# A change to a kernel

A Trainium2 kernel in raw Bass for eight cores. Each change is traced through the code before it is run; then its result is given, and at the end why.

## The inputs

From the reference program:

~~~python
kernel_name = 'mk_sandwich_d1_jaxref_2048_863d0d'
def setup_inputs(seed: int = 0):
    np.random.seed(seed)
    _w = jnp.asarray
    def _L0_attn_setup():
        import jax, jax.numpy as jnp
        import numpy as np
        BATCH, SEQ, D_MODEL, N_HEADS, D_HEAD = (2, 2048, 2048, 16, 128)
        ATTN_SCALE = np.sqrt(D_HEAD).astype(np.float32)
        IGNORE = jnp.float32(-100000.0)
        key = jax.random.key(seed)
        ks = jax.random.split(key, 5)
        init = 1.0 / np.sqrt(D_MODEL)
        return {'x': jax.random.normal(ks[0], (BATCH, SEQ, D_MODEL), jnp.float32), 'W_Q': jax.random.normal(ks[1], (N_HEADS, D_MODEL, D_HEAD), jnp.float32) * init, 'W_K': jax.random.normal(ks[2], (N_HEADS, D_MODEL, D_HEAD), jnp.float32) * init, 'W_V': jax.random.normal(ks[3], (N_HEADS, D_MODEL, D_HEAD), jnp.float32) * init, 'W_O': jax.random.normal(ks[4], (N_HEADS, D_HEAD, D_MODEL), jnp.float32) * init, 'b_Q': jnp.zeros((N_HEADS, D_HEAD), jnp.float32), 'b_K': jnp.zeros((N_HEADS, D_HEAD), jnp.float32), 'b_V': jnp.zeros((N_HEADS, D_HEAD), jnp.float32), 'b_O': jnp.zeros((D_MODEL,), jnp.float32)}
    _L0_attn_in = _L0_attn_setup()
    def _L0_ffn_setup():
        import jax, jax.numpy as jnp
        import numpy as np
        def binarize_weight(w):
            alpha = jnp.mean(jnp.abs(w), axis=tuple(range(1, w.ndim)), keepdims=True)
            bw = jnp.where(w >= 0, 1.0, -1.0) * alpha
            return jax.lax.stop_gradient(bw - w) + w
        key = jax.random.key(seed)
        k1, k2, k3 = jax.random.split(key, 3)
        in_features, out_features = (2048, 2048)
        x = jax.random.normal(k1, (8, 2048, in_features), dtype=jnp.float32)
        std = np.sqrt(2.0 / out_features).astype(np.float32)
        weight = jax.random.normal(k2, (out_features, in_features), dtype=jnp.float32) * std
        bias = jax.random.normal(k3, (out_features,), dtype=jnp.float32) * 0.01
        return {'x': x, 'weight': weight, 'bias': bias}
    _L0_ffn_in = _L0_ffn_setup()
    _d = {
        "L0_attn_x": _L0_attn_in["x"],
        "L0_attn_W_Q": _L0_attn_in["W_Q"],
        "L0_attn_W_K": _L0_attn_in["W_K"],
        "L0_attn_W_V": _L0_attn_in["W_V"],
        "L0_attn_W_O": _L0_attn_in["W_O"],
        "L0_attn_b_Q": _L0_attn_in["b_Q"],
        "L0_attn_b_K": _L0_attn_in["b_K"],
        "L0_attn_b_V": _L0_attn_in["b_V"],
        "L0_attn_b_O": _L0_attn_in["b_O"],
        "L0_ffn_weight": _L0_ffn_in["weight"],
        "L0_ffn_bias": _L0_ffn_in["bias"],
    }
    _x0 = _d["L0_attn_x"]
    _d["L0_attn_x"] = jax.random.normal(jax.random.fold_in(jax.random.key(seed), 1), (8, 2048, 2048), dtype=_x0.dtype)
    del _x0
    return _d
~~~

## The kernel

This version passes the check below. Parts that the changes do not touch are left out, as marked.

~~~python
import math
import numpy as np
import ml_dtypes
import concourse.bass as bass
import concourse.mybir as mybir
from concourse.bass_utils import run_bass_kernel_spmd
F32 = mybir.dt.float32
BF16 = mybir.dt.bfloat16
F8 = mybir.dt.float8e4
AF = mybir.ActivationFunctionType
ALU = mybir.AluOpType
AX = mybir.AxisListType
BF = ml_dtypes.bfloat16
SEQ = 2048
DM = 2048
H = 16
NCH = 16
NT = 16
NG = 4
NPAIR = H // 2
STEPS = 40
NPT = 12
VW = 130
C_ATTN = 1.0 / math.sqrt(128.0)
GBASE = (0, 4, 12, 24)
SIGN_AT = (5, 9, 13, 17, 25, 29, 33, 37)
def place(n):
    h, k = divmod(n, STEPS)
    g = 3 if k >= 24 else 2 if k >= 12 else 1 if k >= 4 else 0
    return h, g, k - GBASE[g]
def fill_groups(h):
    if h == H - 1:
        return [("VB", i) for i in range(4, 16)] + [("P", i) for i in range(4)]
    kn = [("K", i) for i in range(2 if h == 0 else 0, 4)]
    kn += [("Q", 0), ("Q", 1), ("NK", 0), ("Q", 2), ("Q", 3)]
    first = 8 * (h % 2)
    if h == H - 2:
        kn += [("VB", 0), ("VB", 1), ("NQ", 0), ("VB", 2), ("VB", 3)]
    elif h // 2 + 1 < NPAIR:
        v = "VA" if h >= H - 4 else "V"
        kn += [(v, first + i) for i in range(2)] + [("NQ", 0)] + [(v, first + i) for i in range(2, 8)]
    if h == 11:
        kn += [("AL", i) for i in range(4)]
    return kn
COST = {"K": (16, 1.0), "Q": (16, 1.0), "V": (16, 0.5), "VA": (16, 0.26), "VB": (16, 0.26), "NK": (1, 1.5),
        "NQ": (1, 1.5), "AL": (1, 4.0), "P": (16, 1.0)}
def fill_pace(h):
    groups = fill_groups(h)
    split = len(groups)
    if h == H - 1:
        split = 12
# ... lines 52 to 68 left out
SEQ_C = [("P", 1)]
# ... lines 70 to 72 left out
def build_program():
    nc = bass.Bass("TRN2", target_bir_lowering=False)
    x_h = nc.dram_tensor("x", [SEQ, DM], F32, kind="ExternalInput")
    wq_h = nc.dram_tensor("wq", [H, 128, NCH * 128], F32, kind="ExternalInput")
    wk_h = nc.dram_tensor("wk", [H, 128, NCH * 128], F32, kind="ExternalInput")
    wv_h = nc.dram_tensor("wv", [NPAIR, 128, NCH * 256], F32, kind="ExternalInput")
    wo_h = nc.dram_tensor("wo", [H, 128, DM], F32, kind="ExternalInput")
    bqk_h = nc.dram_tensor("bqk", [128, 2 * H], F32, kind="ExternalInput")
    bv_h = nc.dram_tensor("bv", [NPAIR, 256], F32, kind="ExternalInput")
    bo_h = nc.dram_tensor("bo", [DM], F32, kind="ExternalInput")
    fwt_h = nc.dram_tensor("fwt", [DM, DM], F32, kind="ExternalInput")
    fb_h = nc.dram_tensor("fb", [DM], F32, kind="ExternalInput")
    eye_h = nc.dram_tensor("eye", [128, 128], BF16, kind="ExternalInput")
    tri_h = nc.dram_tensor("tri", [128, 128], BF16, kind="ExternalInput")
    onem_h = nc.dram_tensor("onem", [128, 128], BF16, kind="ExternalInput")
    mean_h = nc.dram_tensor("meanw", [128, 128], F32, kind="ExternalInput")
    small_h = nc.dram_tensor("small", [128, 3], F32, kind="ExternalInput")
    out_h = nc.dram_tensor("out", [SEQ, DM], F32, kind="ExternalOutput")
    zs_h = nc.dram_tensor("zs", [SEQ, DM], BF16)
    sg_h = nc.dram_tensor("sg", [NCH, 128, DM], F8)
    R1 = nc.alloc_sbuf_tensor("r1", [128, NCH * SEQ], BF16)
    lnT = R1.rearrange("p (c s) -> p c s", c=NCH)
    R2 = nc.alloc_sbuf_tensor("r2", [128, H * DM], BF16)
    r2f = R2.bitcast(F32)
    xa = [r2f[:, i * DM:(i + 1) * DM] for i in range(4)]
    ln1bf = [R2[:, b:b + DM] for b in (16384, 18432, 28672, 30720)]
    wk0, wq0, wv0 = R2[:, 20480:22528], R2[:, 22528:24576], R2[:, 24576:28672]
    fwst = [r2f[:, i * DM:(i + 1) * DM] for i in range(2)]
    sgn = [R2.bitcast(F8)[:, 16384 + i * DM:16384 + (i + 1) * DM] for i in range(2)]
    bw = R1.bitcast(F8)[:, 0:NCH * DM].rearrange("p (c n) -> p c n", c=NCH)
    r1f = R1.bitcast(F32)
    aacc = r2f[:, 6144:8192]
    WS = nc.alloc_sbuf_tensor("ws", [128, 37504], BF16)
# ... lines 106 to 111 left out
    P = [WS[:, 24704 + i * 512:24704 + (i + 1) * 512] for i in range(NPT)]
# ... lines 113 to 117 left out
    xin = [wsf[:, 0:2048], wsf[:, 2048:4096], r1f[:, 12288:14336], r1f[:, 14336:16384]]
    zT = [WS[:, 8192:10240], WS[:, 10240:12288]]
    s1 = wsf[:, 8192:10240]
    s2 = [wsf[:, 10272:12320], wsf[:, 12352:14400]]
    ln3T = [R1[:, 16384 + i * DM:16384 + (i + 1) * DM] for i in range(2)]
    ln3 = [R1[:, 20480 + i * DM:20480 + (i + 1) * DM] for i in range(2)]
    fbbc, bobc = WS[:, 30848:32896], WS[:, 34944:36992]
    albc = nc.alloc_sbuf_tensor("albc", [128, DM], BF16)
    eye = nc.alloc_sbuf_tensor("eye_sb", [128, 128], BF16)
    tri = nc.alloc_sbuf_tensor("tri_sb", [128, 128], BF16)
    onem = nc.alloc_sbuf_tensor("onem_sb", [128, 128], BF16)
    meanw = nc.alloc_sbuf_tensor("mean_sb", [128, 128], F32)
    bqk = nc.alloc_sbuf_tensor("bqk_sb", [128, 2 * H], F32)
    small = nc.alloc_sbuf_tensor("small_sb", [128, 3], F32)
    eps, tiny, lnc = (small[:, i:i + 1] for i in range(3))
    st6 = [nc.alloc_sbuf_tensor(f"st6_{i}", [128, 24], F32) for i in range(3)]
    mv2 = [nc.alloc_sbuf_tensor(f"mv2_{i}", [128, 2], F32) for i in range(3)]
    rstd = [nc.alloc_sbuf_tensor(f"rstd_{i}", [128, 1], F32) for i in range(3)]
    warm = nc.alloc_sbuf_tensor("warm", [128, 2], F32)
    corr = nc.alloc_sbuf_tensor("corr", [128, 6], F32)
    red = nc.alloc_sbuf_tensor("red", [128, 2], F32)
    gat = nc.alloc_sbuf_tensor("gat", [128, 8], F32)
    mxb = nc.alloc_sbuf_tensor("mxb", [128, 2], F32)
    lgb = nc.alloc_sbuf_tensor("lgb", [128, 4], F32)
    mneg = [nc.alloc_sbuf_tensor(f"mneg_{i}", [128, 1], F32) for i in range(2)]
    rz = [nc.alloc_sbuf_tensor(f"rz_{i}", [128, 2], F32) for i in range(2)]
    sc = [nc.alloc_psum_tensor(f"sc{i}", [128, 512], F32) for i in range(3)]
    zb = [nc.alloc_psum_tensor(f"zb{i}", [128, 512], F32) for i in range(3)]
    fb = [nc.alloc_psum_tensor(f"fb{i}", [128, 512], F32) for i in range(2)]
# ... lines 147 to 149 left out
    ringA = [sc[0], sc[1], fb[0], fb[1]]
    sem = nc.alloc_semaphore
    s_const, s_eye, s_x = sem("const"), sem("eye"), [sem(f"x{i}") for i in range(4)]
    s_x0, s_small, s_warm = sem("x0_left"), sem("small"), sem("warm")
    a_apc = sem("a_apc")
    s_wst, a_cast = [sem(f"wst{i}") for i in range(4)], sem("a_cast")
    s_wk, s_wq, s_wv, s_bv = sem("wk"), sem("wq"), sem("wv"), [sem("bv0"), sem("bv1")]
    s_one = sem("ones")
    s_zw = [sem("zw0"), sem("zw1"), sem("zw2")]
    s_fw, s_sw = [sem("fw0"), sem("fw1")], [sem("sw0"), sem("sw1")]
    s_wo, s_bw = sem("wo"), [sem(f"bw{i}") for i in range(4)]
    s_bo, s_fbb = sem("bo"), sem("fbb")
    s_zt, s_lt = [sem("zt0"), sem("zt1")], [sem("lt0"), sem("lt1")]
    s_xc, s_out = [sem(f"xc{i}") for i in range(4)], [sem("out0"), sem("out1")]
    a_aggr, a_rstd, a_app, a_tr, a_ev = (sem(n) for n in ("a_aggr", "a_rstd", "a_app", "a_tr", "a_ev"))
    k_mm, q_mm, v_mm, nk_mm, nq_mm, al_mm = (sem(n) for n in ("k_mm", "q_mm", "v_mm", "nk_mm", "nq_mm", "al_mm"))
    k_ev, q_ev, v_ev, nk_rd, nq_rd, al_ev = (sem(n) for n in ("k_ev", "q_ev", "v_ev", "nk_rd", "nq_rd", "al_ev"))
    k_sq, q_sq, m_mx, m_neg = sem("k_sq"), sem("q_sq"), sem("m_mx"), sem("m_neg")
    t_sc, t_exp, t_msk, t_av, t_zev = (sem(n) for n in ("t_sc", "t_exp", "t_msk", "t_av", "t_zev"))
    f_abs, f_sgn = sem("f_abs"), sem("f_sgn")
    p_mm, p_ev, p_aggr, p_r2, p_x2, p_ag3, p_r3, p_ln3 = (
        sem(n) for n in ("p_mm", "p_ev", "p_aggr", "p_r2", "p_x2", "p_ag3", "p_r3", "p_ln3"))
    o_mm, o_ev, o_ag4, o_r4, o_cor, o_x3 = (
        sem(n) for n in ("o_mm", "o_ev", "o_ag4", "o_r4", "o_cor", "o_x3"))
    o_cor2, o_fb, o_add = sem("o_cor2"), sem("o_fb"), sem("o_add")
    def freed(h, kind, i):
        return {"K": (k_ev, 4 * (h + 1) + i + 1), "Q": (q_ev, 4 * (h + 1) + i + 1),
                "NK": (nk_rd, h + 2), "NQ": (nq_rd, h + 2),
                "V": (v_ev, 16 * (h // 2 + 1) + i + 1), "AL": (al_ev, i + 1),
                "VA": (v_ev, 16 * (NPAIR - 1) + i + 1), "VB": (v_ev, 16 * NPAIR + i + 1), "P": (p_ev, i + 1),
                "FK": (k_ev, 4 + i + 1)}[kind]
    def msk_done(n):
        h, g, j = place(n)
        return 16 * h + j + 1
# ... lines 184 to 193 left out
    bank_of, before = {}, {}
# ... lines 195 to 201 left out
    bank_c, before_c = {}, {}
    ring_c = [sc[1], sc[2], zb[2], sc[0], zb[0], zb[1], bank_of[(H - 1, "P", 2)], bank_of[(H - 1, "P", 3)]]
    first_c = [(t_exp, H * STEPS - 2), (t_exp, H * STEPS - 1), (t_zev, 8 * H - 2), (t_exp, H * STEPS),
               (t_zev, 8 * H - 1), (t_zev, 8 * H), (p_ev, 3), (p_ev, 4)]
    groups_c = [(kind, i, s) for kind, i in SEQ_C for s in range(4)]
    for m, (kind, i, s) in enumerate(groups_c):
        bank_c[(kind, i, s)] = ring_c[m % 8]
        if m < 8:
            before_c[(kind, i, s)] = first_c[m]
        else:
            pk, pi, ps = groups_c[m - 8]
            before_c[(kind, i, s)] = (p_ev if pk == "P" else o_ev, 4 * pi + ps + 1)
    for s in range(4):
        bank_c[("P", 0, s)] = bank_of[(H - 1, "P", s)]
    def tensor(e):
        def transposes_a(t):
            for half in range(2):
                e.wait_ge((a_app, a_apc)[half], t + 1)
                if t > 1:
                    e.wait_ge(a_ev, 2 * (t - 2) + half + 1)
                for c in range(8):
                    cc = half * 8 + c
                    ins = e.transpose(ta[2 * (t % 2) + half][:, c * 128:(c + 1) * 128],
                                      ln1bf[t % 4][:, cc * 128:(cc + 1) * 128], eye[:])
                ins.then_inc(a_tr, 1)
        def group(kind, i, bank, wk, wq, wv, sq):
            if kind == "K" or kind == "Q" or kind == "FK":
                w = wq if kind == "Q" else wk
                for c in range(NCH):
                    ins = e.matmul(bank[:], w[:, c * 128:(c + 1) * 128], lnT[:, c, i * 512:(i + 1) * 512],
                                   start=(c == 0), stop=(c == NCH - 1))
                    if c == NCH - 1:
                        ins.then_inc(q_mm if kind == "Q" else k_mm, 1)
                    yield
            elif kind == "V":
                for c in range(NCH):
                    ins = e.matmul(bank[:, 0:256], lnT[:, c, i * 128:(i + 1) * 128], wv[:, c * 256:(c + 1) * 256],
                                   start=(c == 0), stop=(c == NCH - 1))
                    if c == NCH - 1:
                        ins.then_inc(v_mm, 1)
                    yield
            elif kind == "VA" or kind == "VB":
                half = 0 if kind == "VA" else 128
                for c in range(NCH):
                    ins = e.matmul(bank[:, 0:128], lnT[:, c, i * 128:(i + 1) * 128],
                                   wv[:, c * 256 + half:c * 256 + half + 128], start=(c == 0), stop=(c == NCH - 1))
                    if c == NCH - 1:
                        ins.then_inc(v_mm, 1)
                    yield
            elif kind == "P":
                for c in range(NCH):
                    ins = e.matmul(bank[:], zT[0][:, c * 128:(c + 1) * 128],
                                   R2[:, c * DM + i * 512:c * DM + (i + 1) * 512], start=(c == 0), stop=(c == NCH - 1))
                    if c == NCH - 1:
                        ins.then_inc(p_mm, 1)
                    yield
            elif kind == "AL":
                e.matmul(bank[:], meanw[:], aacc[:, i * 512:(i + 1) * 512], start=True, stop=True).then_inc(al_mm, 1)
                yield
            else:
                for j in range(4):
                    ins = e.matmul(bank[32 * j:32 * j + 32, :], onem[:, 0:32], sq[:, j * 512:(j + 1) * 512],
                                   start=True, stop=True)
                ins.then_inc(nk_mm if kind == "NK" else nq_mm, 1)
                yield
        def filler():
            for h in range(H):
                for kind, i in fill_groups(h):
# ... lines 270 to 285 left out
                    if kind == "AL":
                        e.wait_ge(f_abs, 4 * NCH)
                    yield from group(kind, i, bank_of[(h, kind, i)], wk1, wq1, wv1, sqb)
        def score(n):
            h, g, j = place(n)
            if n >= 3:
                e.wait_ge(t_exp, n - 2)
            if g == 0 and j == 0:
                e.wait_ge(k_ev, 4 * h + 4)
                e.wait_ge(q_ev, 4 * h + 4)
                if h == 0:
                    e.wait_ge(nq_rd, 1)
            c0 = max(0, j - 4 * g) * 128
            e.matmul(sc[n % 3][:, c0:512], kT[h % 2][:, j * 128:(j + 1) * 128],
                     qT[h % 2][:, g * 512 + c0:(g + 1) * 512], start=True, stop=True).then_inc(t_sc, 1)
        def weigh(n):
            h, g, j = place(n)
# ... lines 303 to 313 left out
            for r in range(r0, 4):
# ... lines 315 to 317 left out
                ins = e.matmul(zb[u % 3][:, (r % 2) * VW:(r % 2) * VW + 129], P[n % NPT][:, r * 128:(r + 1) * 128],
                               V2[(h // 2) % 2][:, j, h % 2, 0:129],
                               start=(j == 0 and r % 2 == 0), stop=(j == 4 * g + r), skip_group_check=True)
            ins.then_inc(t_av, 1)
        e.wait_ge(s_eye, 16)
        for kind, i in order_a:
# ... lines 324 to 365 left out
        def proj(i, s):
            if s == 0:
                e.wait_ge(s_zt[i % 2], 16 * (i // 2 + 1))
            sem_b, v = before_c[("P", i, s)]
            e.wait_ge(sem_b, v)
            for hh in range(H):
                ins = e.matmul(bank_c[("P", i, s)][:], zT[i % 2][:, hh * 128:(hh + 1) * 128],
                               R2[:, hh * DM + s * 512:hh * DM + (s + 1) * 512], start=(hh == 0), stop=(hh == H - 1))
            ins.then_inc(p_mm, 1)
        def ffn(i, s):
            if s == 0:
                e.wait_ge(s_lt[i % 2], 16 * (i // 2 + 1))
            sem_b, v = before_c[("F", i, s)]
            e.wait_ge(sem_b, v)
            for c in range(NCH):
                if i == 0 and s == 0 and c % 4 == 0:
                    e.wait_ge(s_bw[c // 4], 64)
                ins = e.matmul(bank_c[("F", i, s)][:], ln3T[i % 2][:, c * 128:(c + 1) * 128],
                               bw[:, c, s * 512:(s + 1) * 512], start=(c == 0), stop=(c == NCH - 1))
            ins.then_inc(o_mm, 1)
        for kind, i in SEQ_C:
            for s in range(4):
                if kind == "P":
                    proj(i, s)
                else:
                    ffn(i, s)
    def vector(e):
        def stats(src, par):
            for g in range(4):
                e.bn_stats(st6[par][:, 6 * g:6 * g + 6], src[:, 512 * g:512 * (g + 1)])
            e.drain()
            return e.bn_aggr(mv2[par][:], st6[par][:])
        def v_evac(pair, t, bank):
            e.wait_ge(v_mm, 16 * pair + t + 1)
            if t == 0:
                e.wait_ge(s_bv[pair % 2], 16 * (pair // 2 + 1))
                if pair >= 2:
                    e.wait_ge(t_av, (2 * pair - 2) * STEPS)
            e.tensor_tensor(V2[pair % 2][:, t, :, 0:128], bank[:, 0:256].rearrange("p (h e) -> p h e", h=2),
                            bvbc[pair % 2].rearrange("p (h e) -> p h e", h=2), ALU.add).then_inc(v_ev, 1)
        def v_evac_half(t, hh, bank):
            e.wait_ge(v_mm, 16 * (NPAIR - 1 + hh) + t + 1)
            if t == 0 and hh == 0:
                e.wait_ge(s_bv[1], 16 * (NPAIR // 2))
                e.wait_ge(t_av, (H - 4) * STEPS)
            e.tensor_tensor(V2[1][:, t, hh, 0:128], bank[:, 0:128], bvbc[1][:, hh * 128:(hh + 1) * 128],
                            ALU.add).then_inc(v_ev, 1)
        def square(h, which):
            if which == 0:
                e.wait_ge(k_ev, 4 * h + 4)
                if h > 0:
                    e.wait_ge(nq_mm, h)
                e.tensor_mul(sqb, kT[h % 2], kT[h % 2]).then_inc(k_sq, 1)
            else:
                e.wait_ge(q_ev, 4 * h + 4)
                if h > 0:
                    e.wait_ge(nk_mm, h + 1)
                e.tensor_mul(sqb if h > 0 else sqa, qT[h % 2], qT[h % 2]).then_inc(q_sq, 1)
        def norm_max(h, which, bank):
            e.wait_ge(nk_mm if which == 0 else nq_mm, h + 1)
            e.reduce_max(red[:, which:which + 1], bank[:], AX.X).then_inc(nk_rd if which == 0 else nq_rd, 1)
            if which == 1:
                e.wait_ge(nq_rd, h + 1)
# ... lines 429 to 435 left out
                for j in range(1, 4):
                    ins = e.tensor_copy(mxb[32 * j:32 * j + 32, :], mxb[0:32, :])
                ins.then_inc(m_mx, 1)
        def z_evac(h, g, half):
            gi = 4 * h + g
            u = 2 * gi + half
            e.wait_ge(t_av, h * STEPS + GBASE[g] + 4 * g + 2 * half + 2)
            e.reciprocal(rz[half][:].rearrange("p (b e) -> p b e", b=2), zv[u % 3][:, :, 128:129])
            if half == 0 and gi >= 3:
                e.wait_ge(s_zw[gi % 3], 16 * (gi // 3))
            e.drain()
            e.tensor_tensor(zst[gi % 3][:, half * 256:(half + 1) * 256].rearrange("p (b e) -> p b e", b=2),
                            zv[u % 3][:, :, 0:128],
                            rz[half][:].rearrange("p (b e) -> p b e", b=2).to_broadcast([128, 2, 128]),
                            ALU.mult).then_inc(t_zev, 1)
        def sign_abs(c, q):
            cols = slice(q * 512, (q + 1) * 512)
            w = fwst[c % 2][:, cols]
            n = 4 * c + q
            if q == 0:
                e.wait_ge(s_fw[c % 2], 16 * (c // 2 + 1))
                if c >= 2:
                    e.wait_ge(s_sw[c % 2], 16 * (c // 2))
            e.tensor_scalar(sgn[c % 2][:, cols], w, 0.0, 0.5, ALU.is_ge, ALU.subtract, saturate=False).then_inc(f_sgn, 1)
            if c == 0:
                e.scalar_tensor_tensor(aacc[:, cols], w, -1.0, w, ALU.mult, ALU.max).then_inc(f_abs, 1)
            else:
                e.wait_ge(f_sgn, n + 1)
                e.scalar_tensor_tensor(w, w, -1.0, w, ALU.mult, ALU.max)
                e.wait_ge(f_abs, n - 3)
                e.drain()
                e.tensor_tensor(aacc[:, cols], aacc[:, cols], w, ALU.add).then_inc(f_abs, 1)
        def alpha(i, bank):
            e.wait_ge(al_mm, i + 1)
            with nc.allow_low_precision(reason="binarized weight is a bf16 matmul operand"):
                e.tensor_copy(albc[:, i * 512:(i + 1) * 512], bank[:]).then_inc(al_ev, 1)
        def front_evac(i, s):
            e.wait_ge(p_mm, 4 * i + s + 1)
            if s == 0:
                if i == 0:
                    e.wait_ge(s_bo, 16)
                    e.wait_ge(t_av, (H - 2) * STEPS)
                else:
                    e.wait_ge(p_x2, i)
                    e.wait_ge(p_r2, i)
            e.tensor_tensor(s1[:, s * 512:(s + 1) * 512], bank_c[("P", i, s)][:], bobc[:, s * 512:(s + 1) * 512],
                            ALU.add).then_inc(p_ev, 1)
            e.wait_ge(p_ev, 4 * i + s + 1)
            e.bn_stats(st6[0][:, 6 * s:6 * s + 6], s1[:, s * 512:(s + 1) * 512])
            if s == 3:
                e.drain()
                e.bn_aggr(mv2[0][:], st6[0][:]).then_inc(p_aggr, 1)
        e.memset(warm[:, 0:1], 1.0).then_inc(s_warm, 1)
        for i in range(2):
            e.memset(V2[i][:, :, :, 128:129], 1.0).then_inc(s_one, 1)
        def stats_a(t):
# ... lines 492 to 494 left out
            if t == 0:
# ... lines 496 to 501 left out
                e.drain()
                e.bn_aggr(mv2[0][:], st6[0][:]).then_inc(a_aggr, 1)
            else:
                e.wait_ge(s_x[t % 4], 16 * (t // 4 + 1))
                stats(xa[t % 4], t % 3).then_inc(a_aggr, 1)
        def apply_a(t):
            e.drain()
            e.wait_ge(a_rstd, t + 1)
            if t >= 4:
                e.wait_ge(a_tr, 2 * (t - 4) + 1)
            e.tensor_scalar(ln1bf[t % 4][:, 0:1024], xa[t % 4][:, 0:1024], mv2[t % 3][:, 0:1], rstd[t % 3][:, 0:1],
                            ALU.subtract, ALU.mult).then_inc(a_app, 1)
        stats_a(0)
        apply_a(0)
# ... lines 516 to 562 left out
        def front_x2(i):
            xi = xin[i % 4]
            e.wait_ge(p_r2, i + 1)
            e.drain()
            if i >= 4:
                e.wait_ge(o_cor2, i - 3)
            e.tensor_tensor(corr[:, i % 4:i % 4 + 1], mv2[0][:, 0:1], rstd[0][:, 0:1], ALU.mult)
            e.wait_ge(s_xc[i % 4], 16 * (i // 4 + 1))
            e.scalar_tensor_tensor(xi, s1, rstd[0][:, 0:1], xi, ALU.mult, ALU.add).then_inc(p_x2, 1)
            e.wait_ge(p_x2, i + 1)
            if i > 0:
                e.wait_ge(p_r3, i)
                e.wait_ge(p_ln3, i)
            stats(xi, 1).then_inc(p_ag3, 1)
            e.wait_ge(p_ag3, i + 1)
            e.wait_ge(p_r3, i + 1)
            e.scalar_tensor_tensor(corr[:, 5:6], mv2[1][:, 0:1], -1.0, rstd[1][:, 0:1], ALU.mult, ALU.mult).then_inc(o_cor, 1)
        def back_evac(i, s):
            b = i % 2
            e.wait_ge(o_mm, 4 * i + s + 1)
            if s == 0:
                if i == 0:
                    e.wait_ge(s_fbb, 16)
                if i >= 2:
                    e.wait_ge(s_out[b], 16 * (i // 2))
                if i > 0:
                    e.wait_ge(o_r4, i)
            cols = slice(s * 512, (s + 1) * 512)
            e.tensor_tensor(s2[b][:, cols], bank_c[("F", i, s)][:], albc[:, cols], ALU.mult).then_inc(o_ev, 1)
            e.wait_ge(o_ev, 4 * i + s + 1)
            e.tensor_tensor(s2[b][:, cols], s2[b][:, cols], fbbc[:, cols], ALU.add).then_inc(o_fb, 1)
            e.wait_ge(o_fb, 4 * i + s + 1)
            e.bn_stats(st6[2][:, 6 * s:6 * s + 6], s2[b][:, cols])
            if s == 3:
                e.drain()
                e.bn_aggr(mv2[2][:], st6[2][:]).then_inc(o_ag4, 1)
        def back_corr(i):
            e.wait_ge(o_r4, i + 1)
            if i > 0:
                e.wait_ge(o_x3, 4 * i)
            if i == NT - 1:
                for s in range(4):
                    cols = slice(s * 512, (s + 1) * 512)
                    e.scalar_tensor_tensor(s2[i % 2][:, cols], s2[i % 2][:, cols], rstd[2][:, 0:1], xin[i % 4][:, cols],
                                           ALU.mult, ALU.add).then_inc(o_add, 1)
                    if s == 0:
                        shift_corr(i)
            else:
                shift_corr(i)
                e.scalar_tensor_tensor(s2[i % 2], s2[i % 2], rstd[2][:, 0:1], xin[i % 4],
                                       ALU.mult, ALU.add).then_inc(o_add, 4)
        def shift_corr(i):
            e.drain()
            e.scalar_tensor_tensor(corr[:, 4:5], mv2[2][:, 0:1], rstd[2][:, 0:1], corr[:, i % 4:i % 4 + 1],
                                   ALU.mult, ALU.add)
            e.drain()
            e.tensor_scalar(corr[:, 4:5], corr[:, 4:5], -1.0, None, ALU.mult).then_inc(o_cor2, 1)
        front_x2(0)
        for kind, i in SEQ_C:
            for s in range(4):
                if kind == "P":
                    front_evac(i, s)
                else:
                    back_evac(i, s)
            if kind == "P":
                front_x2(i)
            else:
                back_corr(i)
    def scalar(e):
        def rstd_of(par):
            e.activation(rstd[par][:], mv2[par][:, 1:2], AF.Ln, bias=eps, scale=1.0)
            e.drain()
            return e.activation(rstd[par][:], rstd[par][:], AF.Exp, bias=0.0, scale=-0.5)
        def kq_evac(h, kind, i, bank):
            if kind == "K":
                e.wait_ge(k_mm, 4 * h + i + 1)
                e.activation(kT[h % 2][:, i * 512:(i + 1) * 512], bank[:], AF.Identity,
                             bias=bqk[:, H + h:H + h + 1], scale=1.0).then_inc(k_ev, 1)
            else:
                e.wait_ge(q_mm, 4 * h + i + 1)
                e.activation(qT[h % 2][:, i * 512:(i + 1) * 512], bank[:], AF.Identity,
                             bias=bqk[:, h:h + 1], scale=1.0).then_inc(q_ev, 1)
        def bound(h):
            e.wait_ge(m_mx, h + 1)
            e.activation(lgb[:, 0:2], mxb[:], AF.Ln, bias=tiny, scale=1.0)
            e.drain()
            e.activation(lgb[:, 2:3], lgb[:, 0:1], AF.Identity, bias=lnc, scale=0.5)
            e.drain()
            e.activation(lgb[:, 3:4], lgb[:, 1:2], AF.Exp, bias=lgb[:, 2:3], scale=0.5)
            e.drain()
            e.mul(mneg[h % 2][:], lgb[:, 3:4], -1.0).then_inc(m_neg, 1)
        def exponential(n):
            h, g, j = place(n)
            c0 = max(0, j - 4 * g) * 128
            e.wait_ge(t_sc, n + 1)
            if g == 0 and j == 0:
                e.wait_ge(m_neg, h + 1)
            if n >= NPT:
                e.wait_ge(t_av, n - NPT + 1)
            e.activation(P[n % NPT][:, c0:512], sc[n % 3][:, c0:512], AF.Exp, bias=mneg[h % 2][:, 0:1],
                         scale=C_ATTN).then_inc(t_exp, 1)
        def rstd_a(t):
            e.wait_ge(a_aggr, t + 1)
            if t >= 3:
                e.wait_ge(a_app, t - 2)
                e.wait_ge(a_apc, t - 2)
            rstd_of(t % 3).then_inc(a_rstd, 1)
# ... lines 670 to 709 left out
        def front(i):
            e.wait_ge(p_aggr, i + 1)
            if i > 0:
                e.wait_ge(p_x2, i)
            rstd_of(0).then_inc(p_r2, 1)
            e.wait_ge(p_ag3, i + 1)
            if i > 0:
                e.wait_ge(o_cor, i)
            rstd_of(1).then_inc(p_r3, 1)
            e.wait_ge(o_cor, i + 1)
            if i >= 2:
                e.wait_ge(s_lt[i % 2], 16 * (i // 2))
            e.activation(ln3[i % 2], xin[i % 4], AF.Identity, bias=corr[:, 5:6], scale=rstd[1][:, 0:1]).then_inc(p_ln3, 1)
        def back_shift(i):
            e.wait_ge(o_ag4, i + 1)
            if i > 0:
                e.wait_ge(o_add, 4 * i)
            rstd_of(2).then_inc(o_r4, 1)
            e.wait_ge(o_cor2, i + 1)
            if i == NT - 1:
                for s in range(4):
                    cols = slice(s * 512, (s + 1) * 512)
                    e.wait_ge(o_add, 4 * i + s + 1)
                    e.activation(s2[i % 2][:, cols], s2[i % 2][:, cols], AF.Identity, bias=corr[:, 4:5],
                                 scale=1.0).then_inc(o_x3, 1)
            else:
                e.wait_ge(o_add, 4 * i + 4)
                e.activation(s2[i % 2], s2[i % 2], AF.Identity, bias=corr[:, 4:5], scale=1.0).then_inc(o_x3, 4)
        e.wait_ge(v_mm, 16 * (NPAIR + 1))
        front(0)
        for kind, i in SEQ_C:
            if kind == "P":
                front(i)
            else:
                back_shift(i)
    def gpsimd(e):
        def cast(p):
            e.wait_ge(s_wst[p // 2], 16)
            dst = wv0 if p < 4 else wk0 if p < 6 else wq0
            c = (p if p < 4 else p % 2) * 1024
            e.tensor_copy(dst[:, c:c + 1024], wst[p // 2 % 2][:, p % 2 * 1024:p % 2 * 1024 + 1024]).then_inc(a_cast, 1)
        def apply_right(t):
            e.wait_ge(a_rstd, t + 1)
            if t >= 4:
                e.wait_ge(a_tr, 2 * (t - 4) + 2)
            e.tensor_scalar(ln1bf[t % 4][:, 1024:2048], xa[t % 4][:, 1024:2048], mv2[t % 3][:, 0:1], rstd[t % 3][:, 0:1],
                            ALU.subtract, ALU.mult).then_inc(a_apc, 1)
        for t in range(NT):
            if t >= 14:
                e.wait_ge(s_x[t % 4], 16 * (t // 4 + 1))
            if t == 14:
                e.dma_start(wk1, wk_h.ap()[1]).then_inc(s_wk, 16)
            if t == 15:
                e.dma_start(wq1, wq_h.ap()[1]).then_inc(s_wq, 16)
                e.dma_start(wv1, wv_h.ap()[1]).then_inc(s_wv, 16)
            apply_right(t)
            for p in {0: range(4), 4: (4, 5), 5: (6, 7)}.get(t, ()):
                cast(p)
        e.wait_ge(s_const, 16 * 4)
        for h in range(H):
            for k in range(STEPS):
                n = h * STEPS + k
                _, g, j = place(n)
                if j >= 4 * g:
                    r = j - 4 * g
                    e.wait_ge(t_exp, n + 1)
                    blk = P[n % NPT][:, r * 128:(r + 1) * 128]
                    e.tensor_tensor(blk, blk, tri[:], ALU.mult).then_inc(t_msk, 1)
                if k == 23 and h + 2 < H:
                    e.wait_ge(k_mm, 4 * (h + 1) + 4)
                    e.dma_start(wk1, wk_h.ap()[h + 2]).then_inc(s_wk, 16)
                if k == 39 and h + 2 < H:
                    e.wait_ge(q_mm, 4 * (h + 1) + 4)
                    e.dma_start(wq1, wq_h.ap()[h + 2]).then_inc(s_wq, 16)
                if k == 3 and h % 2 == 0 and h >= 2 and h // 2 + 1 < NPAIR:
                    e.wait_ge(v_mm, 16 * (h // 2 + 1))
                    e.dma_start(wv1, wv_h.ap()[h // 2 + 1]).then_inc(s_wv, 16)
                if h == H - 1 and k == 0:
                    e.dma_start(bobc, bo_h.ap().partition_broadcast(128)).then_inc(s_bo, 16)
                    e.wait_ge(nq_mm, H)
                    e.dma_start(fbbc, fb_h.ap().partition_broadcast(128)).then_inc(s_fbb, 16)
                if h == H - 1 and 24 <= k < 32:
                    if k == 24:
                        e.wait_ge(k_mm, 4 * H)
                        e.wait_ge(q_mm, 4 * H)
                        e.wait_ge(v_mm, 16 * (NPAIR + 1))
                    for c in (2 * k - 48, 2 * k - 47):
                        e.dma_start(bw[:, c, :], sg_h.ap()[c]).then_inc(s_bw[c // 4], 16)
                if h in (12, 13) and k in (4, 12, 24, 30):
                    if h == 12 and k == 4:
                        e.wait_ge(al_ev, 4)
                        e.wait_ge(s_sw[0], 16 * 8)
                        e.wait_ge(s_sw[1], 16 * 8)
                    q = (h - 12) * 4 + (4, 12, 24, 30).index(k)
                    for hh in (2 * q, 2 * q + 1):
                        e.dma_start(R2[:, hh * DM:(hh + 1) * DM], wo_h.ap()[hh]).then_inc(s_wo, 16)
    def sync(e):
        def load_bv(pair):
            if pair >= 2:
                e.wait_ge(v_ev, 16 * (pair - 1))
            e.dma_start(bvbc[pair % 2], bv_h.ap()[pair].partition_broadcast(128)).then_inc(s_bv[pair % 2], 16)
        def load_fw(c):
            if c < 2:
                e.wait_ge(a_app, NT)
                e.wait_ge(a_apc, NT)
            else:
                e.wait_ge(f_abs, 4 * (c - 1))
            e.dma_start(fwst[c % 2], fwt_h.ap()[c * 128:(c + 1) * 128, :]).then_inc(s_fw[c % 2], 16)
        def store_sign(c):
            e.wait_ge(f_sgn, 4 * (c + 1))
            e.dma_start(sg_h.ap()[c], sgn[c % 2]).then_inc(s_sw[c % 2], 16)
        e.dma_start(xa[0][:, 0:1024], x_h.ap()[0:128, 0:1024]).then_inc(s_x0, 16)
        e.dma_start(xa[0][:, 1024:2048], x_h.ap()[0:128, 1024:2048]).then_inc(s_x[0], 16)
        e.dma_start(small[:], small_h.ap()).then_inc(s_small, 16)
        e.dma_start(eye[:], eye_h.ap()).then_inc(s_eye, 16)
        def load_weight(p):
            src = (wv_h.ap()[0][:, 0:2048], wv_h.ap()[0][:, 2048:4096], wk_h.ap()[0], wq_h.ap()[0])[p]
            if p >= 2:
                e.wait_ge(a_cast, 2 * (p - 1))
            e.dma_start(wst[p % 2], src).then_inc(s_wst[p], 16)
        load_weight(0)
        load_weight(1)
        for t in range(1, NT):
            if t >= 4:
                e.wait_ge(a_app, t - 3)
                e.wait_ge(a_apc, t - 3)
            e.dma_start(xa[t % 4], x_h.ap()[t * 128:(t + 1) * 128, :]).then_inc(s_x[t % 4], 16)
            if t == 3:
                for dst, src in ((bqk, bqk_h), (tri, tri_h), (onem, onem_h), (meanw, mean_h)):
                    e.dma_start(dst[:], src.ap()).then_inc(s_const, 16)
                load_bv(0)
            if t == 5:
# ... lines 842 to 848 left out
        def load_z(i):
# ... lines 850 to 860 left out
            e.dma_start_transpose(zT[i % 2].rearrange("p (h q) -> p h q", h=H),
                                  zs_h.ap()[i * 128:(i + 1) * 128, :]).then_inc(s_zt[i % 2], 16)
        def turn_ln3(i):
            e.wait_ge(p_ln3, i + 1)
            if i >= 2:
                e.wait_ge(o_mm, 4 * (i - 1))
            e.dma_start_transpose(ln3T[i % 2].rearrange("p (c q) -> p c q", c=NCH), ln3[i % 2]).then_inc(s_lt[i % 2], 16)
        def load_x2(i):
            if i >= 4:
                e.wait_ge(o_x3, 4 * (i - 3))
            elif i == 0:
                e.wait_ge(k_mm, 4 * H)
                e.wait_ge(q_mm, 4 * H)
            else:
                e.wait_ge(v_mm, 16 * (NPAIR + 1))
            e.dma_start(xin[i % 4], x_h.ap()[i * 128:(i + 1) * 128, :]).then_inc(s_xc[i % 4], 16)
        def store_out(i):
            if i == NT - 1:
                for s in range(4):
                    cols = slice(s * 512, (s + 1) * 512)
                    e.wait_ge(o_x3, 4 * i + s + 1)
                    e.dma_start(out_h.ap()[i * 128:(i + 1) * 128, cols], s2[i % 2][:, cols]).then_inc(s_out[i % 2], 16)
            else:
                e.wait_ge(o_x3, 4 * i + 4)
                e.dma_start(out_h.ap()[i * 128:(i + 1) * 128, :], s2[i % 2]).then_inc(s_out[i % 2], 16)
        for h in range(H):
            for g in range(NG):
# ... lines 888 to 891 left out
                if 1 <= h <= 8 and g in (1, 3):
                    c = 2 * (h - 1) + g // 2
                    store_sign(c)
                    if c + 2 < NCH:
                        load_fw(c + 2)
                if h % 2 == 0 and g == 0 and 2 <= h // 2 + 1 < NPAIR:
                    load_bv(h // 2 + 1)
                if h == H - 2 and g == 3:
                    load_x2(0)
                if h == H - 1 and g == 0:
                    load_z(0)
                if h == H - 1 and g == 1:
                    load_z(1)
                if h == H - 1 and g == 2:
# ... lines 906 to 928 left out
_B = 8
_nc_cache = {}
def _get_nc():
    if 0 not in _nc_cache:
        _nc_cache[0] = build_program()
    return _nc_cache[0]
def _chunks(w):
    n, d, m = w.shape
    return np.ascontiguousarray(w.reshape(n, d // 128, 128, m).transpose(0, 2, 1, 3)).reshape(n, 128, -1)
# ... lines 938 to 960 left out
        meanw=np.full((128, 128), 2.0 / DM, np.float32),
# ... lines 962 to 968 left out
~~~

## The check

Each version is built for the chip and then run in the instruction-level simulator with its race detector on. The run must end, and the outputs must be finite and agree with the reference within bounds. A version can fail by a data race, a semaphore race, a deadlock, NaN or inf, wrong values, a read of memory that it has not written, or a refusal by the build. The simulator fills memory that was never written with NaN and refuses most reads of bytes that still belong to an earlier tile.

## Change 1, to the kernel above

~~~diff
--- before.py
+++ after.py
@@ -40,7 +40,7 @@
         v = "VA" if h >= H - 4 else "V"
         kn += [(v, first + i) for i in range(2)] + [("NQ", 0)] + [(v, first + i) for i in range(2, 8)]
     if h == 11:
-        kn += [("AL", i) for i in range(4)]
+        kn += [("AL", 0)]
     return kn
 COST = {"K": (16, 1.0), "Q": (16, 1.0), "V": (16, 0.5), "VA": (16, 0.26), "VB": (16, 0.26), "NK": (1, 1.5),
         "NQ": (1, 1.5), "AL": (1, 4.0), "P": (16, 1.0)}
@@ -90,6 +90,7 @@
     out_h = nc.dram_tensor("out", [SEQ, DM], F32, kind="ExternalOutput")
     zs_h = nc.dram_tensor("zs", [SEQ, DM], BF16)
     sg_h = nc.dram_tensor("sg", [NCH, 128, DM], F8)
+    al_h = nc.dram_tensor("al", [DM], BF16)
     R1 = nc.alloc_sbuf_tensor("r1", [128, NCH * SEQ], BF16)
     lnT = R1.rearrange("p (c s) -> p c s", c=NCH)
     R2 = nc.alloc_sbuf_tensor("r2", [128, H * DM], BF16)
@@ -130,7 +131,8 @@
     bqk = nc.alloc_sbuf_tensor("bqk_sb", [128, 2 * H], F32)
     small = nc.alloc_sbuf_tensor("small_sb", [128, 3], F32)
     eps, tiny, lnc = (small[:, i:i + 1] for i in range(3))
-    st6 = [nc.alloc_sbuf_tensor(f"st6_{i}", [128, 24], F32) for i in range(3)]
+    st6 = [nc.alloc_sbuf_tensor(f"st6_{i}", [128, 30 if i == 2 else 24], F32) for i in range(3)]
+    fin = nc.alloc_sbuf_tensor("fin", [128, 2], F32)
     mv2 = [nc.alloc_sbuf_tensor(f"mv2_{i}", [128, 2], F32) for i in range(3)]
     rstd = [nc.alloc_sbuf_tensor(f"rstd_{i}", [128, 1], F32) for i in range(3)]
     warm = nc.alloc_sbuf_tensor("warm", [128, 2], F32)
@@ -155,6 +157,7 @@
     s_wst, a_cast = [sem(f"wst{i}") for i in range(4)], sem("a_cast")
     s_wk, s_wq, s_wv, s_bv = sem("wk"), sem("wq"), sem("wv"), [sem("bv0"), sem("bv1")]
     s_one = sem("ones")
+    s_alq, s_alb = sem("alpha_out"), sem("alpha_in")
     s_zw = [sem("zw0"), sem("zw1"), sem("zw2")]
     s_fw, s_sw = [sem("fw0"), sem("fw1")], [sem("sw0"), sem("sw1")]
     s_wo, s_bw = sem("wo"), [sem(f"bw{i}") for i in range(4)]
@@ -172,6 +175,7 @@
     o_mm, o_ev, o_ag4, o_r4, o_cor, o_x3 = (
         sem(n) for n in ("o_mm", "o_ev", "o_ag4", "o_r4", "o_cor", "o_x3"))
     o_cor2, o_fb, o_add = sem("o_cor2"), sem("o_fb"), sem("o_add")
+    e_nc, e_xs, e_nm, e_cen, e_cen3 = sem("e_nc"), sem("e_xs"), sem("e_nm"), sem("e_cen"), sem("e_cen3")
     def freed(h, kind, i):
         return {"K": (k_ev, 4 * (h + 1) + i + 1), "Q": (q_ev, 4 * (h + 1) + i + 1),
                 "NK": (nk_rd, h + 2), "NQ": (nq_rd, h + 2),
@@ -211,8 +215,13 @@
         else:
             pk, pi, ps = groups_c[m - 8]
             before_c[(kind, i, s)] = (p_ev if pk == "P" else o_ev, 4 * pi + ps + 1)
+    bank_c[("F", 15, 4)], before_c[("F", 15, 4)] = ring_c[len(groups_c) % 8], (o_ev, 4 * 14 + 1)
     for s in range(4):
         bank_c[("P", 0, s)] = bank_of[(H - 1, "P", s)]
+    def f_cols(i, s):
+        if i == NT - 1 and s >= 3:
+            return (1536, 1792) if s == 3 else (1792, 2048)
+        return s * 512, (s + 1) * 512
     def tensor(e):
         def transposes_a(t):
             for half in range(2):
@@ -256,7 +265,10 @@
                         ins.then_inc(p_mm, 1)
                     yield
             elif kind == "AL":
-                e.matmul(bank[:], meanw[:], aacc[:, i * 512:(i + 1) * 512], start=True, stop=True).then_inc(al_mm, 1)
+                for j in range(4):
+                    ins = e.matmul(bank[32 * j:32 * j + 32, :], meanw[:, 0:32], aacc[:, j * 512:(j + 1) * 512],
+                                   start=True, stop=True)
+                ins.then_inc(al_mm, 1)
                 yield
             else:
                 for j in range(4):
@@ -377,11 +389,12 @@
                 e.wait_ge(s_lt[i % 2], 16 * (i // 2 + 1))
             sem_b, v = before_c[("F", i, s)]
             e.wait_ge(sem_b, v)
+            c0, c1 = f_cols(i, s)
             for c in range(NCH):
                 if i == 0 and s == 0 and c % 4 == 0:
                     e.wait_ge(s_bw[c // 4], 64)
-                ins = e.matmul(bank_c[("F", i, s)][:], ln3T[i % 2][:, c * 128:(c + 1) * 128],
-                               bw[:, c, s * 512:(s + 1) * 512], start=(c == 0), stop=(c == NCH - 1))
+                ins = e.matmul(bank_c[("F", i, s)][:, 0:c1 - c0], ln3T[i % 2][:, c * 128:(c + 1) * 128],
+                               bw[:, c, c0:c1], start=(c == 0), stop=(c == NCH - 1))
             ins.then_inc(o_mm, 1)
         for kind, i in SEQ_C:
             for s in range(4):
@@ -389,12 +402,13 @@
                     proj(i, s)
                 else:
                     ffn(i, s)
+        ffn(NT - 1, 4)
     def vector(e):
         def stats(src, par):
             for g in range(4):
                 e.bn_stats(st6[par][:, 6 * g:6 * g + 6], src[:, 512 * g:512 * (g + 1)])
             e.drain()
-            return e.bn_aggr(mv2[par][:], st6[par][:])
+            return e.bn_aggr(mv2[par][:], st6[par][:, 0:24])
         def v_evac(pair, t, bank):
             e.wait_ge(v_mm, 16 * pair + t + 1)
             if t == 0:
@@ -468,7 +482,7 @@
         def alpha(i, bank):
             e.wait_ge(al_mm, i + 1)
             with nc.allow_low_precision(reason="binarized weight is a bf16 matmul operand"):
-                e.tensor_copy(albc[:, i * 512:(i + 1) * 512], bank[:]).then_inc(al_ev, 1)
+                e.tensor_copy(albc[:, 0:512], bank[:]).then_inc(al_ev, 1)
         def front_evac(i, s):
             e.wait_ge(p_mm, 4 * i + s + 1)
             if s == 0:
@@ -567,6 +581,9 @@
             if i >= 4:
                 e.wait_ge(o_cor2, i - 3)
             e.tensor_tensor(corr[:, i % 4:i % 4 + 1], mv2[0][:, 0:1], rstd[0][:, 0:1], ALU.mult)
+            if i == NT - 1:
+                e.drain()
+                e.tensor_scalar(fin[:, 0:1], corr[:, i % 4:i % 4 + 1], -1.0, None, ALU.mult).then_inc(e_nc, 1)
             e.wait_ge(s_xc[i % 4], 16 * (i // 4 + 1))
             e.scalar_tensor_tensor(xi, s1, rstd[0][:, 0:1], xi, ALU.mult, ALU.add).then_inc(p_x2, 1)
             e.wait_ge(p_x2, i + 1)
@@ -583,34 +600,45 @@
             if s == 0:
                 if i == 0:
                     e.wait_ge(s_fbb, 16)
+                    e.wait_ge(s_alb, 16)
                 if i >= 2:
                     e.wait_ge(s_out[b], 16 * (i // 2))
                 if i > 0:
                     e.wait_ge(o_r4, i)
-            cols = slice(s * 512, (s + 1) * 512)
-            e.tensor_tensor(s2[b][:, cols], bank_c[("F", i, s)][:], albc[:, cols], ALU.mult).then_inc(o_ev, 1)
+            c0, c1 = f_cols(i, s)
+            cols = slice(c0, c1)
+            e.tensor_tensor(s2[b][:, cols], bank_c[("F", i, s)][:, 0:c1 - c0], albc[:, cols], ALU.mult).then_inc(o_ev, 1)
             e.wait_ge(o_ev, 4 * i + s + 1)
             e.tensor_tensor(s2[b][:, cols], s2[b][:, cols], fbbc[:, cols], ALU.add).then_inc(o_fb, 1)
             e.wait_ge(o_fb, 4 * i + s + 1)
             e.bn_stats(st6[2][:, 6 * s:6 * s + 6], s2[b][:, cols])
-            if s == 3:
+            if s == (4 if i == NT - 1 else 3):
                 e.drain()
-                e.bn_aggr(mv2[2][:], st6[2][:]).then_inc(o_ag4, 1)
+                e.bn_aggr(mv2[2][:], st6[2][:, 0:6 * s + 6]).then_inc(o_ag4, 1)
         def back_corr(i):
             e.wait_ge(o_r4, i + 1)
             if i > 0:
                 e.wait_ge(o_x3, 4 * i)
-            if i == NT - 1:
-                for s in range(4):
-                    cols = slice(s * 512, (s + 1) * 512)
-                    e.scalar_tensor_tensor(s2[i % 2][:, cols], s2[i % 2][:, cols], rstd[2][:, 0:1], xin[i % 4][:, cols],
-                                           ALU.mult, ALU.add).then_inc(o_add, 1)
-                    if s == 0:
-                        shift_corr(i)
-            else:
-                shift_corr(i)
-                e.scalar_tensor_tensor(s2[i % 2], s2[i % 2], rstd[2][:, 0:1], xin[i % 4],
-                                       ALU.mult, ALU.add).then_inc(o_add, 4)
+            shift_corr(i)
+            e.scalar_tensor_tensor(s2[i % 2], s2[i % 2], rstd[2][:, 0:1], xin[i % 4],
+                                   ALU.mult, ALU.add).then_inc(o_add, 4)
+        def last_tile():
+            b, xl = (NT - 1) % 2, xin[(NT - 1) % 4]
+            e.wait_ge(o_ag4, NT)
+            e.tensor_scalar(fin[:, 1:2], mv2[2][:, 0:1], -1.0, None, ALU.mult).then_inc(e_nm, 1)
+            for s in range(3):
+                cols = slice(s * 512, (s + 1) * 512)
+                e.tensor_scalar(s2[b][:, cols], s2[b][:, cols], mv2[2][:, 0:1], None, ALU.subtract).then_inc(e_cen, 1)
+            e.wait_ge(o_r4, NT)
+            e.wait_ge(e_xs, 1)
+            for s in range(4):
+                cols = slice(s * 512, (s + 1) * 512)
+                if s < 3:
+                    e.wait_ge(e_cen, s + 1)
+                else:
+                    e.wait_ge(e_cen3, 1)
+                e.scalar_tensor_tensor(s2[b][:, cols], s2[b][:, cols], rstd[2][:, 0:1], xl[:, cols],
+                                       ALU.mult, ALU.add).then_inc(o_add, 1)
         def shift_corr(i):
             e.drain()
             e.scalar_tensor_tensor(corr[:, 4:5], mv2[2][:, 0:1], rstd[2][:, 0:1], corr[:, i % 4:i % 4 + 1],
@@ -624,10 +652,14 @@
                     front_evac(i, s)
                 else:
                     back_evac(i, s)
+                    if i == NT - 1 and s == 0:
+                        back_corr(NT - 2)
             if kind == "P":
                 front_x2(i)
-            else:
+            elif i < NT - 2:
                 back_corr(i)
+        back_evac(NT - 1, 4)
+        last_tile()
     def scalar(e):
         def rstd_of(par):
             e.activation(rstd[par][:], mv2[par][:, 1:2], AF.Ln, bias=eps, scale=1.0)
@@ -720,21 +752,23 @@
             if i >= 2:
                 e.wait_ge(s_lt[i % 2], 16 * (i // 2))
             e.activation(ln3[i % 2], xin[i % 4], AF.Identity, bias=corr[:, 5:6], scale=rstd[1][:, 0:1]).then_inc(p_ln3, 1)
+            if i == NT - 1:
+                e.wait_ge(e_nc, 1)
+                e.wait_ge(p_ln3, NT)
+                e.activation(xin[i % 4], xin[i % 4], AF.Identity, bias=fin[:, 0:1], scale=1.0).then_inc(e_xs, 1)
         def back_shift(i):
             e.wait_ge(o_ag4, i + 1)
             if i > 0:
                 e.wait_ge(o_add, 4 * i)
             rstd_of(2).then_inc(o_r4, 1)
+            if i == NT - 1:
+                e.wait_ge(e_nm, 1)
+                e.activation(s2[i % 2][:, 1536:2048], s2[i % 2][:, 1536:2048], AF.Identity, bias=fin[:, 1:2],
+                             scale=1.0).then_inc(e_cen3, 1)
+                return
             e.wait_ge(o_cor2, i + 1)
-            if i == NT - 1:
-                for s in range(4):
-                    cols = slice(s * 512, (s + 1) * 512)
-                    e.wait_ge(o_add, 4 * i + s + 1)
-                    e.activation(s2[i % 2][:, cols], s2[i % 2][:, cols], AF.Identity, bias=corr[:, 4:5],
-                                 scale=1.0).then_inc(o_x3, 1)
-            else:
-                e.wait_ge(o_add, 4 * i + 4)
-                e.activation(s2[i % 2], s2[i % 2], AF.Identity, bias=corr[:, 4:5], scale=1.0).then_inc(o_x3, 4)
+            e.wait_ge(o_add, 4 * i + 4)
+            e.activation(s2[i % 2], s2[i % 2], AF.Identity, bias=corr[:, 4:5], scale=1.0).then_inc(o_x3, 4)
         e.wait_ge(v_mm, 16 * (NPAIR + 1))
         front(0)
         for kind, i in SEQ_C:
@@ -797,7 +831,7 @@
                         e.dma_start(bw[:, c, :], sg_h.ap()[c]).then_inc(s_bw[c // 4], 16)
                 if h in (12, 13) and k in (4, 12, 24, 30):
                     if h == 12 and k == 4:
-                        e.wait_ge(al_ev, 4)
+                        e.wait_ge(al_ev, 1)
                         e.wait_ge(s_sw[0], 16 * 8)
                         e.wait_ge(s_sw[1], 16 * 8)
                     q = (h - 12) * 4 + (4, 12, 24, 30).index(k)
@@ -878,7 +912,7 @@
             if i == NT - 1:
                 for s in range(4):
                     cols = slice(s * 512, (s + 1) * 512)
-                    e.wait_ge(o_x3, 4 * i + s + 1)
+                    e.wait_ge(o_add, 4 * i + s + 1)
                     e.dma_start(out_h.ap()[i * 128:(i + 1) * 128, cols], s2[i % 2][:, cols]).then_inc(s_out[i % 2], 16)
             else:
                 e.wait_ge(o_x3, 4 * i + 4)
@@ -896,6 +930,13 @@
                         load_fw(c + 2)
                 if h % 2 == 0 and g == 0 and 2 <= h // 2 + 1 < NPAIR:
                     load_bv(h // 2 + 1)
+                if h == 12 and g == 1:
+                    e.wait_ge(al_ev, 1)
+                    for j in range(4):
+                        e.dma_start(al_h.ap()[512 * j:512 * (j + 1)], albc[32 * j:32 * j + 1, 0:512]).then_inc(s_alq, 16)
+                if h == 12 and g == 2:
+                    e.wait_ge(s_alq, 16 * 4)
+                    e.dma_start(albc[:], al_h.ap().partition_broadcast(128)).then_inc(s_alb, 16)
                 if h == H - 2 and g == 3:
                     load_x2(0)
                 if h == H - 1 and g == 0:
~~~

### Trace

1. The hunks in order:
 - `fill_groups`: head 11 gets one `("AL", 0)` instead of four.
 - New DRAM `al` [2048] BF16; `st6[2]` grows to 30 columns; new `fin` [128,2] F32.
 - New semaphores `s_alq`, `s_alb`, `e_nc`, `e_xs`, `e_nm`, `e_cen`, `e_cen3`.
 - Bank and guard for `("F", 15, 4)`; `f_cols` halves the last 512 columns of tile 15.
 - Tensor: AL becomes four 32-partition matmuls; `ffn` takes `f_cols`; an extra `ffn(15, 4)`.
 - Vector: `alpha` copies to `albc[:, 0:512]`; `front_x2(15)` writes `fin[:, 0:1]`; `back_corr(14)` moves behind `back_evac(15, 0)`; new `last_tile`.
 - Scalar: tile 15 shifts `xin[3]` and centres columns 1536:2048.
 - Gpsimd: `al_ev` target 4 becomes 1. Sync: last store waits on `o_add`; `albc` goes out to `al` and back as a broadcast.

2. AL. Quadrant j is `bank[32 * j:32 * j + 32, :]`, with stationary `meanw[:, 0:32]` (128×32) and moving `aacc[:, j*512:(j+1)*512]`. Does one `start=True` spoil another's result? The Trainium skill's PSUM page limits the clearing to the bank times the quadrants written, and each matmul is complete in itself, so no. Partitions 32j..32j+31 all hold alpha for columns 512j.. . FP32 operands were used here already; a 32-column output at partitions 0/32/64/96 is the shape NK uses. The increment is on the fourth matmul, and matmuls complete in program order, so `al_mm` 1 covers all four.

3. Consumers of the count. `alpha(0)` waits `al_mm` 1 and gives `al_ev` 1. `freed` for AL returns `(al_ev, 1)`. Gpsimd's `wait_ge(al_ev, 1)` guards the overwrite of R2 12288:16384 (`aacc`), whose readers finished before `al_ev`. The vector lines that call `alpha`, and the construction of `bank_of`, are left out. Dropping three groups may change the `fb` alternation in later heads; `ring_c` takes `bank_of[(15, "P", 2)]` by name with `(p_ev, 3)`, so it follows whichever bank results.

4. The trip of alpha through DRAM. Sync at h=12, g=1 waits `al_ev` 1, then four DMAs read `albc[32j, 0:512]` into `al[512j:512j+512]`. All four add 16 to `s_alq`; the wait is for 64, the full sum, so no partial completion can satisfy it. Then the broadcast overwrites all of `albc`: its WAR against the four reads and RAW on `al` are both behind 64, and the WAW against the vector copy is behind `al_ev`. The first vector reader is `back_evac(0, 0)`, which waits `s_alb` 16. Both sides are BF16, so HWDGE has no cast.

5. Does the output shape [512] against source [1, 512] get refused? Both name 512 elements, and the DMA moves contiguous runs; the Trainium skill does not say whether the builder compares ranks. This remains a build risk, not a shown fault. Can sync block for ever at `al_ev`? AL needs `f_abs` 64, whose last weight load is issued at h=7 or earlier and last sign store at h=8; both precede h=12 on sync. No cycle there.

6. Tile 15 split. `f_cols(15, 3)` is 1536:1792 and `f_cols(15, 4)` is 1792:2048, each 256 wide; other tiles return 512-wide ranges. `o_mm` for tile 15 runs 61..65, and `back_evac(15, 4)` waits 4·15+4+1 = 65. `o_ev` and `o_fb` also reach 65. Statistics go to `st6[2][:, 24:30]` and `bn_aggr` reads 0:30, all five written. Tiles before read 0:24, and `stats` also slices to 24. Are unequal groups (512 three times, 256 twice) weighted right? Each record is six wide, which leaves room for counts alongside means and spreads; the Trainium skill does not say how the aggregation weighs them. Correctness needs count weighting.

7. Bank of `("F", 15, 4)`. With P 1..15 and F 0..15, `SEQ_C` would have 31 entries and 124 groups; 124 mod 8 = 4, `zb[0]`. The prior owner is group 116, entry 29, s=0. `(o_ev, 57)` matches F14 s=0 when the sequence ends F14, F15. The rest of `SEQ_C` is left out; the constant fits that ending. F15 s=0..3 sit at indices 0..3, disjoint from it.

8. The moved `back_corr(14)`. Vector order now is F14 evacuations, `back_evac(15, 0)`, `back_corr(14)`, then F15 s=1. `back_evac(15, 0)` waits `o_mm` 61, `s_out[1]` 112 (tiles 1,3..13, seven stores) and `o_r4` 15. Scalar's `back_shift(14)` waits `o_ag4` 15 and `o_add` 56, emits `o_r4` 15 before waiting `o_cor2` 15, so vector can proceed. Then `shift_corr(14)` still finds tile 14's `mv2[2]`, since tile 15's `bn_aggr` comes after s=4. `corr[:, 4:5]` was last read for tile 13, covered by `o_x3` 56.

9. Could that move close a cycle? F15 s=0 needs `ln3T[1]`, hence `p_ln3` 16 from scalar's `front(15)`. With F14, F15 last, `front(15)` precedes `back_shift(14)` on scalar. `turn_ln3(15)` waits `o_mm` 56, tile 13's. A cycle needs sync to issue `store_out(14)`, which waits `o_x3` 60, ahead of `turn_ln3(15)`. Those sync lines are left out; nothing printed puts them in that order.

10. `xin[3]` and `fin`. Vector writes `corr[:, 3:4]`, drains, and writes `fin[:, 0:1]` with `e_nc`. Scalar waits `e_nc` 1 and `p_ln3` 16 before shifting `xin[3]` in place; the vector statistics of it precede `p_ag3` 16, which `front(15)` already awaited. Vector's later read waits `e_xs` 1.

11. `last_tile`. After `o_ag4` 16, vector writes `fin[:, 1:2]` and centres columns 0:1536, while scalar centres 1536:2048 after its own `o_ag4` 16 and `e_nm` 1: disjoint columns. `bn_stats` reads are finished by the drain before `bn_aggr`. Scalar's rewrite of `rstd[2]` waits `o_add` 60, which follows tile 14's last reader. The final multiply waits `o_r4` 16, `e_xs`, and `e_cen` s+1 or `e_cen3`. The result is (s2−mean)·rstd + (xin−corr[3]), the same as the old s2·rstd + xin − mean·rstd − corr[3].

12. Removed signals. `o_cor2` now stops at 15 and `o_x3` at 60. Printed waits on them need at most 15 (`back_shift(14)`) and 60 (`store_out(14)`). The final stores wait `o_add` 61..64, given by the four final operations; the scalar step on those columns precedes them. `s_out[1]` still gains four increments.

13. No race, lost wait or wrong formula appears in the printed lines. The riskiest new access is the broadcast over `albc`, closed by `e.wait_ge(s_alq, 16 * 4)` and `e.wait_ge(s_alb, 16)`. The residue is the rank of the four small DMAs, unequal groups in `bn_aggr`, and the hidden sync tail. The forecast is a pass.

Verdict before the run: it passes the check (chance of passing: 77 in 100).

### Result

The version passed the check. It also gave the right result on a Trainium2 chip.

## Why change 1 passed

A near version read memory that it had not written, or went out of bounds:

~~~text
RuntimeError: Attempt to read data for sbuf tensor st6_2 (id: 18) accessed memory that's partially uninitialized
~~~

From that version to this one:

~~~diff
--- before.py
+++ after.py
@@ -409,5 +409,5 @@
                 e.bn_stats(st6[par][:, 6 * g:6 * g + 6], src[:, 512 * g:512 * (g + 1)])
             e.drain()
-            return e.bn_aggr(mv2[par][:], st6[par][:])
+            return e.bn_aggr(mv2[par][:], st6[par][:, 0:24])
         def v_evac(pair, t, bank):
             e.wait_ge(v_mm, 16 * pair + t + 1)
@@ -653,7 +653,9 @@
                 else:
                     back_evac(i, s)
+                    if i == NT - 1 and s == 0:
+                        back_corr(NT - 2)
             if kind == "P":
                 front_x2(i)
-            elif i < NT - 1:
+            elif i < NT - 2:
                 back_corr(i)
         back_evac(NT - 1, 4)
~~~

The change widens `st6[2]` from 24 to 30 columns so that tile 15 can hold a fifth statistics record. That buffer has an earlier user. `stats_a` calls `stats(xa[t % 4], t % 3)`, so at t = 2 `par` is 2, and the four `bn_stats` calls fill columns 0 to 23 only. Columns 24 to 29 are first written by `back_evac(15, 4)`, near the end of the run.

What keeps this right is `return e.bn_aggr(mv2[par][:], st6[par][:, 0:24])`. The near version had `st6[par][:]` there, which for `par` 2 takes in the six unwritten columns. Its message names `st6_2` as "partially uninitialized". The message gives no tile, so t = 2, the first such call, is the likely reader. The other hunk only moves `back_corr(14)` behind `back_evac(15, 0)`; `back_corr` touches no column of `st6`, so that hunk plays no part in this fault.

`back_evac` keeps the same balance: it aggregates `st6[2][:, 0:6 * s + 6]`, which is 24 columns for tiles 0 to 14 and 30 for tile 15, where all five records have been written. The rule comes from the check, which refuses a read of unwritten memory; the message shows it applied.

The trace in hindsight. The forecast was right. Step 6 decided it, with "`stats` also slices to 24", but it did not connect that slice to `stats(xa[t % 4], t % 3)`, which reaches `st6[2]` at t = 2, long before the fifth record exists. Step 13 put the greatest risk on the `albc` broadcast instead. The run settles the rank doubt of step 5, since the four small DMAs built. On the weighting doubt of step 6 it shows only that three groups of 512 and two of 256 gave values within the bounds in the simulator and a right result on the chip; the bounds are not printed, so it does not prove that the aggregation weighs by count. Steps 3, 7 and 9 rested partly on left-out lines (`bank_of`, the rest of `SEQ_C`, the sync tail); the pass shows no fault there.

To carry over. When one buffer of an indexed set is widened for a late use, check every whole-buffer read of that set, and work out which index values reach the widened member before the new columns are written.
